# Gated delta-rule attention gated by a mixture-of-experts FFN, plus residual

A Trainium2 kernel in Tile, and a series of changes to it. Each change is traced through the code, then its result is given.

The kernel normalises `x`, computes decay, beta and routing rows into `rows_d`, and runs the FFN into `gate_d` with matmuls split into `F32R` high and low parts. For each of the 64 steps `(j, b)`, `keys` builds the key matrices and spills them to DRAM, and `substitute(j)` inverts the 32 × 32 diagonal blocks of a whole group on GpSimd. `fill(n)` prepares one step, with `merge` joining the blocks into `xt`, while `recur(n - 1)` runs the chunk recurrence of the step before and `finish` writes the output. These parts, `finish` apart, are Python generators, so the order of their yields sets the order of the code. Tile derives every semaphore and slot wait from that order, and the two `xts` and two `tfs` buffers alternate by step.

## The inputs

The reference program's inputs, by name, type and shape:

~~~text
L0_attn_hidden_states: float32 [4, 512, 256]
L0_attn_W_qkv: float32 [256, 8192]
L0_attn_W_z: float32 [256, 4096]
L0_attn_W_b: float32 [256, 32]
L0_attn_W_a: float32 [256, 32]
L0_attn_conv_w: float32 [8192, 4]
L0_attn_dt_bias: float32 [32]
L0_attn_A_log: float32 [32]
L0_attn_norm_w: float32 [128]
L0_attn_W_out: float32 [4096, 256]
L0_ffn_W_router: float32 [8, 256]
L0_ffn_W_sgate: float32 [1, 256]
L0_ffn_Ws_gate_up: float32 [256, 1408]
L0_ffn_Ws_down: float32 [704, 256]
L0_ffn_We_gate_up: float32 [8, 256, 352]
L0_ffn_We_down: float32 [8, 176, 256]
~~~

## The kernel

This version passes the check below.

~~~python
from collections import deque
from contextlib import ExitStack
import concourse.bass as bass
import concourse.tile as tile
from concourse import mybir
from concourse.masks import make_identity, make_lower_triangular, make_upper_triangular
from concourse._compat import with_exitstack
F32 = mybir.dt.float32
AF = mybir.ActivationFunctionType
ALU = mybir.AluOpType
AX = mybir.AxisListType
PSUM = bass.MemoryType.PSUM
P = 128
B, T, D = 4, 512, 256
NT = B * T // P
TB = T // P
KT = D // P
NK, NV = 16, 32
REP = NV // NK
DH = 128
CONV = 4
E, I_MOE, I_SH = 8, 176, 704
NS = 2 * NV + E + 1
M = REP * TB
Q = P // 32
PITCH = 32 * P + 32
LAG = 7
F32R = mybir.dt.float32r
DRAM = bass.MemoryType.DRAM
def bc(ap, n):
    return ap.unsqueeze(1).to_broadcast([ap.shape[0], n, ap.shape[1]])
def col(ap, m):
    return ap.unsqueeze(2).to_broadcast([ap.shape[0], ap.shape[1], m])
@with_exitstack
def gated_delta_ffn_kernel(
    ctx: ExitStack,
    tc: tile.TileContext,
    x, w_qkv, w_z, w_b, w_a, conv_w, dt_bias, a_log, norm_w, w_out,
    w_router, w_sgate, ws_gate_up, ws_down, we_gate_up, we_down,
    out,
):
    nc = tc.nc
    x_t = x.flatten_outer_dims().rearrange("(t p) d -> p t d", p=P)
    out_t = out.flatten_outer_dims().rearrange("(t p) d -> p t d", p=P)
    const = ctx.enter_context(tc.tile_pool(name="const", bufs=1))
    ps = ctx.enter_context(tc.tile_pool(name="ps", bufs=2, space=PSUM))
    dram = ctx.enter_context(tc.tile_pool(name="dram", bufs=1, space=DRAM))
    def bank(pool, tag, bufs):
        return pool.tile([P, 512], F32, tag=tag, bufs=bufs, name=f"ps_{tag}")
    def pj_bank():
        return bank(ps, "pj", 2)
    def mm_bank():
        return bank(ps, "mm", 2)
    def split(src, hi, lo):
        nc.scalar.copy(hi, src)
        nc.vector.tensor_tensor(lo, src, hi.bitcast(F32), ALU.subtract)
    def mm3(out_, lh, ll, rh, rl, start, stop):
        nc.tensor.matmul(out_, lhsT=lh, rhs=rh, start=start, stop=False)
        nc.tensor.matmul(out_, lhsT=lh, rhs=rl, start=False, stop=False)
        nc.tensor.matmul(out_, lhsT=ll, rhs=rh, start=False, stop=stop)
    ident4 = const.tile([P, TB, P], F32, name="ident4")
    for c in range(TB):
        make_identity(nc, ident4[:, c, :])
    ident = ident4[:, 0, :]
    xh = const.tile([P, KT, NT * P], F32R, name="xh")
    xl = const.tile([P, KT, NT * P], F32R, name="xl")
    acc = const.tile([P, NT, D], F32, name="acc")
    cw = const.tile([P, 64, CONV], F32, name="cw")
    nw = const.tile([P, 1], F32, name="nw")
    neg_eg = const.tile([P, NT, NV], F32, name="neg_eg")
    eg_rest = const.tile([P, NT, NV], F32, name="eg_rest")
    eg_all = const.tile([P, NT, NV], F32, name="eg_all")
    half = const.tile([P, 16], F32, name="half")
    nc.gpsimd.memset(half, 0.5)
    mhalf = const.tile([P, 16], F32, name="mhalf")
    nc.gpsimd.memset(mhalf, -0.5)
    xts = [const.tile([P, M, P], F32, name=f"xt{i}") for i in range(2)]
    tfs = [const.tile([P, M, 64], F32, name=f"tf{i}") for i in range(2)]
    for a in (*xts, *tfs):
        nc.gpsimd.memset(a, 0.0)
    NR = 3 * NV + E + 1
    rows_d = dram.tile([NR, NT * P], F32, name="rows_d")
    beta_d = dram.tile([NK, B, REP, T], F32, name="beta_d")
    gate_d = dram.tile([B, P, TB, D], F32, name="gate_d")
    phase = ExitStack()
    ps4 = phase.enter_context(tc.tile_pool(name="ps4", bufs=4, space=PSUM))
    def big_bank():
        return bank(ps4, "big", 4)
    with tc.tile_pool(name="pre", bufs=1) as pre, tc.tile_pool(name="pre2", bufs=2) as pre2:
        upper = pre.tile([P, P], F32, name="upper")
        make_upper_triangular(nc, upper, 1.0, diag=True)
        slow = pre.tile([P, P], F32, name="slow")
        make_lower_triangular(nc, slow, 1.0, diag=False)
        ones = pre.tile([P, P], F32, name="ones")
        nc.gpsimd.memset(ones, 1.0)
        before = pre.tile([P, E, E], F32, name="before")
        nc.gpsimd.memset(before, 1.0)
        nc.gpsimd.affine_select(
            out=before, in_=before, pattern=[[1, E], [-1, E]], compare_op=ALU.is_gt,
            fill=0.0, base=0, channel_multiplier=0,
        )
        eps_ln = pre.tile([P, 1], F32, name="eps_ln")
        nc.gpsimd.memset(eps_ln, 1e-5)
        wsm = pre.tile([P, KT, NS], F32, name="wsm")
        rs_rows = pre.tile([E + 1, D], F32, name="rs_rows")
        dtb = pre.tile([P, NV], F32, name="dtb")
        ea = pre.tile([P, NV], F32, name="ea")
        xbs = []
        for b in range(B):
            xb = pre.tile([P, TB, D], F32, name=f"xb{b}")
            nc.sync.dma_start(out=xb, in_=x_t[:, b * TB : (b + 1) * TB, :])
            xbs.append(xb)
        nc.scalar.dma_start(out=wsm[:, :, 0:NV], in_=w_b.rearrange("(k p) n -> p k n", p=P))
        nc.scalar.dma_start(out=wsm[:, :, NV : 2 * NV], in_=w_a.rearrange("(k p) n -> p k n", p=P))
        nc.scalar.dma_start(out=rs_rows[0:E, :], in_=w_router)
        nc.scalar.dma_start(out=rs_rows[E : E + 1, :], in_=w_sgate)
        nc.scalar.dma_start(out=dtb, in_=dt_bias.partition_broadcast(P))
        nc.scalar.dma_start(out=ea, in_=a_log.partition_broadcast(P))
        nc.scalar.dma_start(out=nw, in_=norm_w.unsqueeze(1))
        nc.scalar.dma_start(out=cw, in_=conv_w.rearrange("(c p) w -> p c w", p=P))
        pt = big_bank()
        for k in range(KT):
            nc.tensor.transpose(pt[:, k * 16 : k * 16 + E + 1], rs_rows[:, k * P : (k + 1) * P], ident[: E + 1, : E + 1])
        nc.vector.tensor_copy(
            wsm[:, :, 2 * NV : NS], pt[:, 0 : KT * 16].rearrange("p (k n) -> p k n", k=KT)[:, :, 0 : E + 1]
        )
        sm = pre.tile([P, NT, NS], F32, name="sm")
        for b in range(B):
            xb = xbs[b]
            st = pre2.tile([P, TB, 6], F32, name="st")
            mv = pre2.tile([P, TB, 2], F32, name="mv")
            for t in range(TB):
                nc.vector.bn_stats(st[:, t, :], xb[:, t, :])
                nc.vector.bn_aggr(mv[:, t, :], st[:, t, :])
            sd = pre2.tile([P, TB], F32, name="sd")
            nc.scalar.activation(sd, mv[:, :, 1], AF.Sqrt, bias=eps_ln)
            rstd = pre2.tile([P, TB], F32, name="rstd")
            nc.vector.reciprocal(rstd, sd)
            xn = pre2.tile([P, TB, D], F32, name="xn")
            for t in range(TB):
                nc.vector.tensor_scalar(
                    xn[:, t, :], xb[:, t, :], mv[:, t, 0:1], rstd[:, t : t + 1], ALU.subtract, ALU.mult
                )
            xnT = pre2.tile([P, KT, T], F32, name="xnT")
            for k in range(KT):
                pt = big_bank()
                for t in range(TB):
                    nc.tensor.transpose(pt[:, t * P : (t + 1) * P], xn[:, t, k * P : (k + 1) * P], ident)
                nc.scalar.copy(xnT[:, k, :], pt)
                tok = slice(b * T, (b + 1) * T)
                split(pt, xh[:, k, tok], xl[:, k, tok])
            pt = big_bank()
            for t in range(TB):
                for k in range(KT):
                    nc.tensor.matmul(
                        pt[:, t * P : t * P + NS], lhsT=xnT[:, k, t * P : (t + 1) * P], rhs=wsm[:, k, :],
                        start=(k == 0), stop=(k == KT - 1),
                    )
            nc.vector.tensor_copy(
                sm[:, b * TB : (b + 1) * TB, :], pt.rearrange("p (t n) -> p t n", t=TB)[:, :, 0:NS]
            )
        cols = pre.tile([P, NT, NR], F32, name="cols")
        nc.scalar.activation(cols[:, :, 0:NV], sm[:, :, 0:NV], AF.Sigmoid)
        nc.scalar.activation(cols[:, :, NR - 1], sm[:, :, NS - 1], AF.Sigmoid)
        nc.scalar.activation(ea, ea, AF.Exp)
        av = pre.tile([P, NT, NV], F32, name="av")
        nc.vector.tensor_tensor(av, sm[:, :, NV : 2 * NV], bc(dtb, NT), ALU.add)
        sp = pre.tile([P, NT, NV], F32, name="sp")
        nc.scalar.activation(sp, av, AF.Abs)
        nc.scalar.activation(sp, sp, AF.Exp, scale=-1.0)
        s1 = pre.tile([P, NT, NV], F32, name="s1")
        nc.vector.tensor_scalar(s1, sp, 2.0, None, ALU.add)
        nc.vector.reciprocal(s1, s1)
        nc.vector.tensor_tensor(s1, s1, sp, ALU.mult)
        s2 = pre.tile([P, NT, NV], F32, name="s2")
        nc.vector.tensor_tensor(s2, s1, s1, ALU.mult)
        nc.vector.tensor_scalar(sp, s2, 1.0 / 17.0, None, ALU.mult)
        for n in (15, 13, 11, 9, 7, 5, 3):
            nc.vector.scalar_tensor_tensor(sp, sp, 1.0 / n, s2, ALU.add, ALU.mult)
        nc.vector.scalar_tensor_tensor(sp, sp, 1.0, s1, ALU.add, ALU.mult)
        nc.vector.tensor_scalar(av, av, 0.0, None, ALU.max)
        nc.vector.scalar_tensor_tensor(sp, sp, 2.0, av, ALU.mult, ALU.add)
        g = pre.tile([P, NT, NV], F32, name="g")
        nc.vector.scalar_tensor_tensor(g, sp, -1.0, bc(ea, NT), ALU.mult, ALU.mult)
        nc.vector.tensor_scalar(g, g, -256.0, None, ALU.max)
        nc.scalar.activation(cols[:, :, NV : 2 * NV], g, AF.Exp)
        gf = g.rearrange("p t h -> p (t h)")
        eg = cols[:, :, 2 * NV : 3 * NV]
        for lhs, dst in ((upper, eg), (slow, eg_rest), (ones, eg_all)):
            pt = big_bank()
            nc.tensor.matmul(pt, lhsT=lhs, rhs=gf, start=True, stop=True)
            nc.scalar.activation(dst, pt.rearrange("p (t h) -> p t h", t=NT), AF.Exp)
        nc.vector.tensor_scalar(neg_eg, eg, -1.0, None, ALU.mult)
        lg = sm[:, :, 2 * NV : 2 * NV + E]
        mx = pre.tile([P, NT], F32, name="mx")
        nc.vector.tensor_reduce(mx, lg, AX.X, ALU.max)
        pr = pre.tile([P, NT, E], F32, name="pr")
        nc.vector.tensor_tensor(pr, lg, col(mx, E), ALU.subtract)
        nc.scalar.activation(pr, pr, AF.Exp)
        nc.vector.tensor_reduce(mx, pr, AX.X, ALU.add)
        nc.vector.reciprocal(mx, mx)
        nc.vector.tensor_tensor(pr, pr, col(mx, E), ALU.mult)
        rank = pre.tile([P, NT, E], F32, name="rank")
        for t in range(NT):
            mine, other = col(pr[:, t, :], E), bc(pr[:, t, :], E)
            tie = pre2.tile([P, E, E], F32, name="tie")
            nc.vector.tensor_tensor(tie, other, mine, ALU.is_equal)
            nc.vector.tensor_tensor(tie, tie, before, ALU.mult)
            gt = pre2.tile([P, E, E], F32, name="gt")
            nc.vector.tensor_tensor(gt, other, mine, ALU.is_gt)
            nc.vector.tensor_tensor(gt, gt, tie, ALU.add)
            nc.vector.tensor_reduce(rank[:, t, :], gt, AX.X, ALU.add)
        nc.vector.scalar_tensor_tensor(cols[:, :, 3 * NV : 3 * NV + E], rank, 2.0, pr, ALU.is_lt, ALU.mult)
        rows = pre.tile([NR, NT, P], F32, name="rows")
        for b in range(B):
            pt = big_bank()
            for t in range(TB):
                nc.tensor.transpose(pt[:NR, t * P : (t + 1) * P], cols[:, b * TB + t, :], ident)
            nc.scalar.copy(rows[:, b * TB : (b + 1) * TB, :], pt[:NR, :].rearrange("p (t n) -> p t n", t=TB))
        nc.vector.memset(rows[NV : 2 * NV, :, 0], 0.0)
        nc.sync.dma_start(out=rows_d, in_=rows.rearrange("p t n -> p (t n)"))
        for r in range(REP):
            nc.sync.dma_start(
                out=beta_d[:, :, r, :], in_=rows_d[r:NV:REP, :].rearrange("j (b t) -> j b t", b=B)
            )
    k_d = ctx.enter_context(tc.tile_pool(name="k_d", bufs=LAG + 4, space=DRAM))
    inv_d = ctx.enter_context(tc.tile_pool(name="inv_d", bufs=3, space=DRAM))
    wk_p = ctx.enter_context(tc.tile_pool(name="wk_p", bufs=2))
    kp = ctx.enter_context(tc.tile_pool(name="kp", bufs=2))
    sub = ctx.enter_context(tc.tile_pool(name="sub", bufs=1))
    def load(pool, src, n, name):
        raw = kp.tile([P, KT, n], F32, name="raw", tag="raw")
        nc.sync.dma_start(out=raw, in_=src.rearrange("(k p) n -> p k n", p=P))
        hi = pool.tile([P, KT, n], F32R, name=f"{name}h")
        lo = pool.tile([P, KT, n], F32R, name=f"{name}l")
        split(raw, hi, lo)
        return hi, lo
    def channels(w, cols_, ct, b, dst):
        tok = slice(b * T, (b + 1) * T)
        pm = pj_bank()
        for k in range(KT):
            mm3(
                pm, w[0][:, k, cols_], w[1][:, k, cols_], xh[:, k, tok], xl[:, k, tok],
                start=(k == 0), stop=(k == KT - 1),
            )
        nc.scalar.activation(dst, pm, AF.Copy, scale=cw[:, ct, CONV - 1 : CONV])
        for d in range(1, CONV):
            w_ = CONV - 1 - d
            nc.vector.scalar_tensor_tensor(
                dst[:, d:], pm[:, : T - d], cw[:, ct, w_ : w_ + 1], dst[:, d:], ALU.mult, ALU.add
            )
        nc.scalar.activation(dst, dst, AF.Silu)
    spilled, groups = {}, {}
    def keys(j, b):
        if b == 0:
            groups[j] = dict(
                wk=load(wk_p, w_qkv[:, (NK + j) * DH : (NK + j + 1) * DH], DH, "wk"),
                lb=sub.tile([P, 32, 32], F32, name="lb"),
            )
            groups[j]["beta"] = sub.tile([P, 32], F32, name="bb")
            nc.sync.dma_start(
                out=groups[j]["beta"], in_=beta_d[j].rearrange("b r (p t) -> (b r p) t", t=32)
            )
        gr = groups[j]
        abs_ = []
        for r in range(REP):
            a = kp.tile([P, T], F32, name="ab")
            nc.sync.dma_start(
                out=a, in_=rows_d[NV + REP * j + r, b * T : (b + 1) * T].partition_broadcast(P)
            )
            abs_.append(a)
        ke = kp.tile([P, 1 + REP, T], F32, name="ke")
        kT = ke[:, 0, :]
        channels(gr["wk"], slice(0, DH), NK + j, b, kT)
        yield
        pk = mm_bank()
        for c in range(TB):
            cs = slice(c * P, (c + 1) * P)
            nc.tensor.matmul(pk[:, cs], lhsT=kT[:, cs], rhs=kT[:, cs], start=True, stop=True)
        at = kp.tile([P, REP, T], F32, name="at")
        for r in range(REP):
            nc.vector.tensor_tensor_scan(
                ke[:, 1 + r, :], abs_[r], ident4.rearrange("p c t -> p (c t)"), 0.0, ALU.mult, ALU.add
            )
            nc.vector.tensor_tensor(at[:, r, :], pk, ke[:, 1 + r, :], ALU.mult)
        at_d = k_d.tile([M * Q * PITCH], F32, name="at_d")
        whole = at_d.rearrange("(m y) -> m y", m=M)[:, : P * P].rearrange("m (i t) -> i m t", i=P)
        nc.sync.dma_start(out=whole, in_=at.rearrange("p r (c t) -> p (r c) t", c=TB))
        ke_d = k_d.tile([P, (1 + REP) * T], F32, name="ke_d")
        nc.sync.dma_start(out=ke_d, in_=ke.rearrange("p n t -> p (n t)"))
        diag = at_d.rearrange("(p y) -> p y", y=PITCH)[:, : 32 * P].rearrange("p (i t) -> p i t", i=32)
        n = M * Q
        nc.sync.dma_start(out=gr["lb"][b * n : (b + 1) * n, :, :], in_=diag[:, :, 0:32])
        spilled[j, b] = dict(at=whole, ke=ke_d)
        if b == B - 1:
            pending.append(substitute(j))
        yield
    def substitute(j):
        gr = groups[j]
        lb, beta = gr["lb"], gr["beta"]
        w = sub.tile([P, 32, 32], F32, name="w")
        nn = sub.tile([P, 32], F32, name="nn")
        wd = w.rearrange("p t a -> p (t a)")[:, 0 : 32 * 32 : 33]
        ld = lb.rearrange("p i t -> p (i t)")[:, 0 : 32 * 32 : 33]
        nc.gpsimd.memset(w, 0.0)
        nc.vector.tensor_scalar(nn, ld, 1e-6, None, ALU.add)
        n_d = inv_d.tile([P, 32], F32, name="n_d")
        nc.sync.dma_start(out=n_d, in_=nn)
        rn = sub.tile([P, 32], F32, name="rn")
        nc.vector.reciprocal(rn, nn)
        cb = sub.tile([P, 32], F32, name="cb")
        nc.vector.tensor_tensor(cb, rn, beta, ALU.mult)
        nc.vector.tensor_copy(wd, cb)
        nc.gpsimd.tensor_tensor(lb, lb, bc(cb, 32), ALU.mult)
        n_r = sub.tile([B * M, P], F32, name="n_r")
        nc.sync.dma_start(out=n_r, in_=n_d.rearrange("(m q) t -> m (q t)", q=Q))
        pt = mm_bank()
        nc.tensor.transpose(pt[:, : B * M], n_r, ident[: B * M, : B * M])
        rk = wk_p.tile([P, B, TB], F32, name="rk")
        nc.vector.tensor_copy(rk, pt[:, : B * M].rearrange("p (b r c) -> p b r c", b=B, r=REP)[:, :, 0, :])
        nc.gpsimd.tensor_tensor(
            rk.rearrange("p b c -> p (b c)"), rk.rearrange("p b c -> p (b c)"), half, ALU.pow
        )
        gr["rk"] = rk
        yield
        for i in range(31):
            nt, na = 31 - i, i + 1
            tmp = sub.tile([P, 256], F32, name="tmp", bufs=2)
            tv = tmp[:, : nt * na].rearrange("p (t a) -> p t a", t=nt)
            nc.gpsimd.tensor_tensor(tv, col(lb[:, i, i + 1 :], na), bc(w[:, i, :na], nt), ALU.mult)
            nc.gpsimd.tensor_tensor(w[:, i + 1 :, :na], w[:, i + 1 :, :na], tv, ALU.subtract)
            yield
        w_d = inv_d.tile([P, 32 * 32], F32, name="w_d")
        nc.sync.dma_start(out=w_d, in_=w.rearrange("p t a -> p (t a)"))
        w2 = sub.tile([P, 32, 32], F32, name="w2")
        nc.vector.tensor_copy(w2, w.rearrange("p t a -> p a t"))
        w2_d = inv_d.tile([P, 32 * 32], F32, name="w2_d")
        nc.sync.dma_start(out=w2_d, in_=w2.rearrange("p a t -> p (a t)"))
        gr["w"], gr["w2"] = w_d, w2_d
        yield
    pending = []
    def work(n):
        for _ in range(n):
            if pending and next(pending[0], 0) == 0:
                pending.pop(0)
    def ffn():
        NE = E * I_MOE // P
        tiles = [(n * P, P) for n in range(NE)] + [(n, min(P, I_SH - n)) for n in range(0, I_SH, P)]
        with tc.tile_pool(name="ff", bufs=1) as ff, tc.tile_pool(name="ff2", bufs=2) as ff2:
            we = ff.tile([P, KT, 2, E * I_MOE], F32, name="we")
            ws = ff.tile([P, KT, 2, I_SH], F32, name="ws")
            wdn = ff.tile([P, len(tiles), D], F32, name="wdn")
            for k in range(KT):
                for u in range(2):
                    nc.sync.dma_start(
                        out=we[:, k, u, :].rearrange("p (e i) -> p e i", e=E),
                        in_=we_gate_up[:, k * P : (k + 1) * P, u * I_MOE : (u + 1) * I_MOE].rearrange("e p i -> p e i"),
                    )
            nc.sync.dma_start(
                out=wdn[:, 0:NE, :],
                in_=we_down.rearrange("e i d -> (e i) d").rearrange("(n p) d -> p n d", p=P),
            )
            for k in range(KT):
                nc.sync.dma_start(
                    out=ws[:, k, :, :],
                    in_=ws_gate_up[k * P : (k + 1) * P, :].rearrange("p (u i) -> p u i", u=2),
                )
            full = I_SH // P
            nc.sync.dma_start(
                out=wdn[:, NE : NE + full, :], in_=ws_down[: full * P, :].rearrange("(n p) d -> p n d", p=P)
            )
            nc.sync.dma_start(out=wdn[: I_SH - full * P, NE + full, :], in_=ws_down[full * P :, :])
            yield
            def down(n, m, pd2, hh, hl, dh, dl):
                for t in range(TB):
                    ts_ = slice(t * P, (t + 1) * P)
                    mm3(
                        pd2[t // 2][:, (t % 2) * D : (t % 2 + 1) * D],
                        hh[:m, ts_], hl[:m, ts_], dh[:m, :], dl[:m, :],
                        start=(n == 0 and t % 2 == 0), stop=(n == len(tiles) - 1 and t % 2 == 1),
                    )
            for b0 in range(0, B, 2):
                pds = [[big_bank(), big_bank()] for _ in range(2)]
                last = None
                for n, (c0, m) in enumerate(tiles):
                    raw = (we if n < NE else ws)[:, :, :, c0 : c0 + m]
                    uh = ff2.tile([P, KT, 2, P], F32R, name="uh")
                    ul = ff2.tile([P, KT, 2, P], F32R, name="ul")
                    split(raw, uh[:, :, :, :m], ul[:, :, :, :m])
                    dh = ff2.tile([P, D], F32R, name="dh")
                    dl = ff2.tile([P, D], F32R, name="dl")
                    split(wdn[:m, n, :], dh[:m, :], dl[:m, :])
                    cb = ff2.tile([P, 2, T], F32, name="cbr")
                    if n < NE:
                        p0 = 0
                        while p0 < m:
                            e = (c0 + p0) // I_MOE
                            p1 = min(m, (e + 1) * I_MOE - c0)
                            row = rows_d[3 * NV + e, b0 * T : (b0 + 2) * T]
                            nc.sync.dma_start(
                                out=cb[p0:p1, :, :].rearrange("p b t -> p (b t)"), in_=row.partition_broadcast(p1 - p0)
                            )
                            p0 = p1
                    else:
                        row = rows_d[NR - 1, b0 * T : (b0 + 2) * T]
                        nc.sync.dma_start(
                            out=cb[:m, :, :].rearrange("p b t -> p (b t)"), in_=row.partition_broadcast(m)
                        )
                    for i in range(2):
                        tok = slice((b0 + i) * T, (b0 + i + 1) * T)
                        pg, pu = pj_bank(), pj_bank()
                        for u, p_ in enumerate((pg, pu)):
                            for k in range(KT):
                                mm3(
                                    p_[:m, :], uh[:, k, u, :m], ul[:, k, u, :m], xh[:, k, tok], xl[:, k, tok],
                                    start=(k == 0), stop=(k == KT - 1),
                                )
                        sg = ff2.tile([P, T], F32, name="sg")
                        nc.scalar.activation(sg[:m, :], pg[:m, :], AF.Silu)
                        nc.gpsimd.tensor_tensor(sg[:m, :], sg[:m, :], cb[:m, i, :], ALU.mult)
                        h = ff2.tile([P, T], F32, name="h")
                        nc.vector.tensor_tensor(h[:m, :], pu[:m, :], sg[:m, :], ALU.mult)
                        hh = ff2.tile([P, T], F32R, name="hh")
                        hl = ff2.tile([P, T], F32R, name="hl")
                        split(h[:m, :], hh[:m, :], hl[:m, :])
                        if last:
                            down(*last)
                        last = (n, m, pds[i], hh, hl, dh, dl)
                        yield
                down(*last)
                for i in range(2):
                    for h_ in range(2):
                        gt = ff2.tile([P, 2, D], F32, name="gt")
                        nc.scalar.activation(gt.rearrange("p t d -> p (t d)"), pds[i][h_], AF.Silu)
                        nc.sync.dma_start(out=gate_d[b0 + i][:, 2 * h_ : 2 * h_ + 2, :], in_=gt)
    steps = [(j, b) for j in range(NK) for b in range(B)]
    def first_keys():
        for n in range(LAG):
            yield from keys(*steps[n])
    ahead = first_keys()
    next(ahead)
    for i, _ in enumerate(ffn()):
        if i % 3 == 0:
            next(ahead, None)
        work(1)
    for _ in ahead:
        work(2)
    while pending:
        work(1)
    phase.close()
    ps_c = ctx.enter_context(tc.tile_pool(name="ps_c", bufs=1, space=PSUM))
    wts = ctx.enter_context(tc.tile_pool(name="wts", bufs=2))
    mg = ctx.enter_context(tc.tile_pool(name="mg", bufs=1))
    cv = ctx.enter_context(tc.tile_pool(name="cv", bufs=2))
    rc = ctx.enter_context(tc.tile_pool(name="rc", bufs=2))
    halves = {}
    for tag, n in (("rec", 2), ("o", 1)):
        halves[tag] = deque()
        for i in range(n):
            t = ps_c.tile([P, 2, 256], F32, name=f"ps_{tag}{i}")
            halves[tag] += [t[:, 0, :], t[:, 1, :]]
    def half_bank(tag):
        halves[tag].rotate(-1)
        return halves[tag][-1]
    def rec_bank():
        return half_bank("rec")
    def o_bank():
        return half_bank("o")
    def mg_bank():
        return ps_c.tile([P, 512], F32, name="ps_mg", tag="mg")
    def load_group(j):
        gr = groups[j]
        gr["wq"] = load(wts, w_qkv[:, j * DH : (j + 1) * DH], DH, "wq")
        v0 = (2 * NK + REP * j) * DH
        gr["wv"] = load(wts, w_qkv[:, v0 : v0 + REP * DH], REP * DH, "wv")
        gr["wz"] = load(wts, w_z[:, j * REP * DH : (j + 1) * REP * DH], REP * DH, "wz")
        raw = kp.tile([P, REP, D], F32, name="raw", tag="raw")
        nc.sync.dma_start(
            out=raw, in_=w_out[j * REP * DH : (j + 1) * REP * DH, :].rearrange("(r p) d -> p r d", p=P)
        )
        wo = wts.tile([P, REP, D], F32, name="wo")
        nc.scalar.activation(wo, raw, AF.Copy, scale=nw)
        gr["wo"] = wo
    loaded = {}
    def fetch_inverse(n):
        j, b = steps[n]
        gr, tf = groups[j], tfs[n % 2]
        at = mg.tile([P, M, P], F32, name="at_m")
        nc.sync.dma_start(out=at, in_=spilled[j, b]["at"])
        w1 = gr["w"].rearrange("(b m q) (t a) -> b q t m a", b=B, m=M, t=32)
        for q in range(Q - 1):
            qs = slice(32 * q, 32 * q + 32)
            nc.sync.dma_start(out=tf[qs, :, 32 * (q % 2) : 32 * (q % 2) + 32], in_=w1[b, q])
        loaded.setdefault(n, {})["at"] = at
    def fetch_keys(n):
        j, b = steps[n]
        ke = cv.tile([P, 1 + REP, T], F32, name="ke2")
        nc.sync.dma_start(out=ke.rearrange("p n t -> p (n t)"), in_=spilled[j, b]["ke"])
        qe = cv.tile([P, REP, (TB - 1) * P], F32, name="qe")
        nc.sync.dma_start(
            out=qe,
            in_=rows_d[2 * NV + REP * j : 2 * NV + REP * (j + 1), b * T + P : (b + 1) * T].partition_broadcast(P),
        )
        loaded.setdefault(n, {}).update(ke=ke, qe=qe)
    def merge(n):
        xt, tf, at = xts[n % 2], tfs[n % 2], loaded[n]["at"]
        pb = mg_bank()
        py, px = pb[:, : M * 32], pb[:, M * 32 :]
        y = mg.tile([P, M, 32], F32, name="y")
        for a in (0, 64):
            lo, up = slice(a, a + 32), slice(a + 32, a + 64)
            for m in range(M):
                nc.tensor.matmul(
                    py[up, m * 32 : m * 32 + 32], lhsT=at[lo, m, up], rhs=tf[lo, m, 0:32], start=True, stop=True
                )
            nc.vector.tensor_scalar(y[up, :, :].rearrange("p m t -> p (m t)"), py[up, :], -1.0, None, ALU.mult)
        yield
        for a in (0, 64):
            lo, up = slice(a, a + 32), slice(a + 32, a + 64)
            for m in range(M):
                nc.tensor.matmul(
                    px[lo, m * 32 : m * 32 + 32], lhsT=y[up, m, :], rhs=xt[up, m, up], start=True, stop=True
                )
            nc.scalar.copy(xt[lo, :, up], px[lo, :].rearrange("p (m t) -> p m t", m=M))
        up = slice(32, 64)
        for m in range(M):
            nc.tensor.matmul(
                px[up, m * 32 : m * 32 + 32], lhsT=xt[up, m, up], rhs=y[up, m, :], start=True, stop=True
            )
        nc.scalar.copy(tf[up, :, 0:32], px[up, :].rearrange("p (m t) -> p m t", m=M))
        yield
        pb = mg_bank()
        for m in range(M):
            nc.tensor.matmul(
                pb[64:, m * 64 : m * 64 + 64], lhsT=at[0:64, m, 64:], rhs=tf[0:64, m, :], start=True, stop=True
            )
        y2 = mg.tile([P, M, 64], F32, name="y2")
        nc.scalar.activation(y2[64:, :, :].rearrange("p m t -> p (m t)"), pb[64:, :], AF.Copy, scale=-1.0)
        yield
        for m in range(M):
            nc.tensor.matmul(
                pb[0:64, m * 64 : m * 64 + 64], lhsT=y2[64:, m, :], rhs=xt[64:, m, 64:], start=True, stop=True
            )
        nc.scalar.copy(xt[0:64, :, 64:], pb[0:64, :].rearrange("p (m t) -> p m t", m=M))
        loaded[n]["xt"] = xt
        yield
    def fill(n):
        mine = n < len(steps)
        k_next = n + LAG - 1
        kg = keys(*steps[k_next]) if k_next < len(steps) else iter(())
        if not mine:
            for _ in kg:
                yield
            return
        j, b = steps[n]
        gr, t0 = groups[j], b * TB
        v = loaded[n]
        xt, w2 = xts[n % 2], gr["w2"].rearrange("(b m q) (i t) -> b q i m t", b=B, m=M, i=32)
        for q in range(Q):
            qs = slice(32 * q, 32 * q + 32)
            nc.sync.dma_start(out=xt[qs, :, qs], in_=w2[b, q])
        fetch_keys(n)
        ke, qe = v["ke"], v["qe"]
        kT = ke[:, 0, :]
        mr = merge(n)
        def transposed(src, cs_):
            pt = mm_bank()
            for c in cs_:
                nc.tensor.transpose(pt[:, c * P : (c + 1) * P], src[:, c * P : (c + 1) * P], ident)
            return pt
        qT = cv.tile([P, T], F32, name="qT")
        channels(gr["wq"], slice(0, DH), j, b, qT)
        yield
        vr = cv.tile([P, TB, REP, DH], F32, name="vr")
        vT = []
        for r in range(REP):
            a = cv.tile([P, T], F32, name="vT")
            channels(gr["wv"], slice(r * DH, (r + 1) * DH), 2 * NK + REP * j + r, b, a)
            vT.append(a)
            yield
            if r == 0:
                next(mr)
                yield
        pt = transposed(qT, range(TB))
        nq = cv.tile([P, TB], F32, name="nq")
        for c in range(TB):
            junk = cv.tile([P, DH], F32, name="junk")
            nc.scalar.activation(junk, pt[:, c * P : (c + 1) * P], AF.Square, accum_out=nq[:, c : c + 1])
        nc.vector.tensor_scalar(nq, nq, DH * 1e-6, DH * 1e-12, ALU.mult, ALU.add)
        for r in range(REP):
            nc.gpsimd.tensor_tensor(qe[:, r, :], qe[:, r, :], qT[:, P:], ALU.mult)
        yield
        next(mr)
        yield
        pq = mm_bank()
        for c in range(TB):
            cs = slice(c * P, (c + 1) * P)
            nc.tensor.matmul(pq[:, cs], lhsT=kT[:, cs], rhs=qT[:, cs], start=True, stop=True)
        for r in range(REP):
            nc.vector.tensor_tensor(ke[:, 1 + r, :], pq, ke[:, 1 + r, :], ALU.mult)
        yield
        next(mr)
        yield
        next(kg, None)
        yield
        for r in range(REP):
            pt = transposed(vT[r], range(TB))
            nc.vector.tensor_tensor(
                vr[:, :, r, :], pt.rearrange("p (c d) -> p c d", c=TB), col(gr["rk"][:, b, :], DH), ALU.mult
            )
            yield
        next(mr)
        if n + 1 < len(steps):
            fetch_inverse(n + 1)
        yield
        pt = transposed(kT, range(TB - 1))
        kte = cv.tile([P, REP, TB - 1, DH], F32, name="kte")
        for r in range(REP):
            nc.vector.tensor_tensor(
                kte[:, r, :, :], pt[:, : (TB - 1) * P].rearrange("p (c d) -> p c d", c=TB - 1),
                col(eg_rest[:, t0 : t0 + TB - 1, REP * j + r], DH), ALU.mult,
            )
        yield
        next(kg, None)
        yield
        zs = cv.tile([P, TB, REP * DH], F32, name="zs")
        for tp in range(TB // 2):
            pz = pj_bank()
            for t in range(2):
                tok = slice((t0 + 2 * tp + t) * P, (t0 + 2 * tp + t + 1) * P)
                for k in range(KT):
                    mm3(
                        pz[:, t * 256 : (t + 1) * 256], xh[:, k, tok], xl[:, k, tok], gr["wz"][0][:, k, :],
                        gr["wz"][1][:, k, :], start=(t == 0 and k == 0), stop=(t == 1 and k == KT - 1),
                    )
            nc.scalar.activation(zs[:, 2 * tp : 2 * tp + 2, :].rearrange("p t n -> p (t n)"), pz, AF.Silu)
            yield
        v.update(nq=nq, kte=kte, vr=vr, zs=zs)
    deferred = deque()
    def tail():
        if deferred:
            deferred.popleft()()
    def recur(n):
        j, b = steps[n]
        v = loaded.pop(n)
        t0, wo, xt = b * TB, groups[j]["wo"], v["xt"]
        heads = [REP * j + r for r in range(REP)]
        ke, zs, vr = v["ke"], v["zs"], v["vr"]
        def gated(c, po, rs):
            for r in range(REP):
                rd = slice(r * DH, (r + 1) * DH)
                nc.vector.scalar_tensor_tensor(
                    zs[:, c, rd], po[:, rd], rs[:, r : r + 1], zs[:, c, rd], ALU.mult, ALU.mult
                )
        def turn(c, ogT):
            pt = mm_bank()
            for i in range(2 * REP):
                nc.tensor.transpose(
                    pt[:, i * P : (i + 1) * P], zs[:, c - 1 + i // REP, (i % REP) * DH : (i % REP + 1) * DH], ident
                )
            nc.scalar.copy(ogT.rearrange("p n t -> p (n t)"), pt)
        def project(c, ogT):
            pp = mm_bank()
            for i in range(2 * REP):
                nc.tensor.matmul(
                    pp[:, (i // REP) * D : (i // REP + 1) * D], lhsT=ogT[:, i, :], rhs=wo[:, i % REP, :],
                    start=(i == 0), stop=(i == 2 * REP - 1),
                )
            dst = acc[:, t0 + c - 1 : t0 + c + 1, :].rearrange("p t d -> p (t d)")
            if j == 0:
                nc.vector.tensor_copy(dst, pp)
            else:
                nc.vector.tensor_tensor(dst, dst, pp, ALU.add)
            if j == NK - 1:
                finish(t0 + c - 1)
        st = None
        for c in range(TB):
            cs = slice(c * P, (c + 1) * P)
            tt = t0 + c
            if st is not None:
                pks = rec_bank()
                nc.tensor.matmul(
                    pks, lhsT=ke[:, 0, cs], rhs=st.rearrange("p r d -> p (r d)"), start=True, stop=True
                )
                for r, h in enumerate(heads):
                    nc.vector.scalar_tensor_tensor(
                        vr[:, c, r, :], pks[:, r * DH : (r + 1) * DH], neg_eg[:, tt, h : h + 1], vr[:, c, r, :],
                        ALU.mult, ALU.add,
                    )
                yield
            tail()
            yield
            pw = rec_bank()
            for r in range(REP):
                nc.tensor.matmul(
                    pw[:, r * DH : (r + 1) * DH], lhsT=xt[:, r * TB + c, :], rhs=vr[:, c, r, :], start=True, stop=True
                )
            y = rc.tile([P, REP, DH], F32, name="yy")
            nc.scalar.copy(y.rearrange("p r d -> p (r d)"), pw)
            yield
            tail()
            yield
            sn = None
            if c < TB - 1:
                pu = rec_bank()
                for r in range(REP):
                    nc.tensor.matmul(
                        pu[:, r * DH : (r + 1) * DH], lhsT=v["kte"][:, r, c, :], rhs=y[:, r, :], start=True, stop=True
                    )
                sn = rc.tile([P, REP, DH], F32, name="sn", bufs=3)
                if st is None:
                    nc.vector.tensor_copy(sn.rearrange("p r d -> p (r d)"), pu)
                else:
                    for r, h in enumerate(heads):
                        nc.vector.scalar_tensor_tensor(
                            sn[:, r, :], st[:, r, :], eg_all[:, tt, h : h + 1], pu[:, r * DH : (r + 1) * DH],
                            ALU.mult, ALU.add,
                        )
            po = o_bank()
            if st is not None:
                for r in range(REP):
                    nc.tensor.matmul(
                        po[:, r * DH : (r + 1) * DH], lhsT=v["qe"][:, r, (c - 1) * P : c * P], rhs=st[:, r, :],
                        start=(r == 0), stop=False,
                    )
            for r in range(REP):
                nc.tensor.matmul(
                    po[:, r * DH : (r + 1) * DH], lhsT=ke[:, 1 + r, cs], rhs=y[:, r, :],
                    start=(st is None and r == 0), stop=(r == REP - 1),
                )
            st = sn
            ss = rc.tile([P, REP], F32, name="ss")
            for r in range(REP):
                junk = rc.tile([P, DH], F32, name="junk2")
                nc.scalar.activation(junk, po[:, r * DH : (r + 1) * DH], AF.Square, accum_out=ss[:, r : r + 1])
            rs = rc.tile([P, REP], F32, name="rs")
            nc.vector.scalar_tensor_tensor(
                rs, ss, 1.0 / DH, v["nq"][:, c : c + 1].to_broadcast([P, REP]), ALU.mult, ALU.add
            )
            nc.gpsimd.tensor_tensor(rs, rs, mhalf[:, :REP], ALU.pow)
            deferred.append(lambda c=c, po=po, rs=rs: gated(c, po, rs))
            if c % 2 == 1:
                ogT = rc.tile([P, 2 * REP, P], F32, name="ogT")
                deferred.append(lambda c=c, ogT=ogT: turn(c, ogT))
                deferred.append(lambda c=c, ogT=ogT: project(c, ogT))
            yield
            tail()
            yield
    def finish(t):
        ts_ = slice(t, t + 2)
        both = kp.tile([P, 2, 2, D], F32, name="both", tag="at")
        xb, gb = both[:, 0, :, :], both[:, 1, :, :]
        nc.sync.dma_start(out=xb, in_=x_t[:, ts_, :])
        nc.sync.dma_start(out=gb, in_=gate_d[t // TB][:, t % TB : t % TB + 2, :])
        a = acc[:, ts_, :]
        nc.vector.tensor_tensor(a, a, gb, ALU.mult)
        nc.vector.tensor_tensor(xb, xb, a, ALU.add)
        nc.sync.dma_start(out=out_t[:, ts_, :], in_=xb)
    n_fill, n_recur = 19, 23
    load_group(0)
    fetch_inverse(0)
    for _ in fill(0):
        pass
    for n, (j, b) in enumerate(steps):
        if b == 1 and j + 1 < NK:
            load_group(j + 1)
        rec, done = recur(n), 0
        for i, _ in enumerate(fill(n + 1)):
            work(1)
            while done < (i + 1) * n_recur // n_fill:
                next(rec, None)
                done += 1
        for _ in rec:
            work(1)
    while deferred:
        tail()
_INS = [
    "L0_attn_hidden_states", "L0_attn_W_qkv", "L0_attn_W_z", "L0_attn_W_b", "L0_attn_W_a", "L0_attn_conv_w",
    "L0_attn_dt_bias", "L0_attn_A_log", "L0_attn_norm_w", "L0_attn_W_out", "L0_ffn_W_router", "L0_ffn_W_sgate",
    "L0_ffn_Ws_gate_up", "L0_ffn_Ws_down", "L0_ffn_We_gate_up", "L0_ffn_We_down",
]
_OUTS = [((B, T, D), "float32")]
def kernel(**inputs):
    import numpy as _np
    import concourse.bacc as _bacc
    from concourse.bass_utils import run_bass_kernel_spmd as _run
    nc = _bacc.Bacc("TRN2", target_bir_lowering=False, num_devices=1)
    arrays, args = {}, []
    for name in _INS:
        a = _np.ascontiguousarray(inputs[name])
        arrays[f"in_{name}_dram"] = a
        args.append(nc.dram_tensor(f"in_{name}_dram", a.shape, mybir.dt.from_np(a.dtype), kind="ExternalInput").ap())
    for i, (shape, dtype) in enumerate(_OUTS):
        dt = mybir.dt.from_np(_np.dtype(dtype))
        args.append(nc.dram_tensor(f"out_{i}_dram", shape, dt, kind="ExternalOutput").ap())
    with tile.TileContext(nc) as tc:
        gated_delta_ffn_kernel(tc, *args)
    r = _run(nc, [arrays], core_ids=[0])
    return r.results[0]["out_0_dram"]
~~~

## The check

Each version is built for the chip and then run in the instruction-level simulator with its race detector on. The run must end, and the outputs must be finite and agree with the reference within bounds. A version can fail by a data race (a PSUM bank conflict among them), a semaphore race, a deadlock, NaN or inf, wrong values, a read of memory that it has not written, or a refusal by the build. The simulator fills memory that was never written with NaN and refuses most reads of bytes that still belong to an earlier tile. Tile gives a tile its slot at its first write; tiles of one tag take their slots in the order in which the code first writes them, while other ready work may be reordered; a deadlock over slots is found when the kernel is built.

## Change 1, to the kernel above

~~~diff
--- before.py
+++ after.py
@@ -484,13 +484,17 @@
     loaded = {}
     def fetch_inverse(n):
         j, b = steps[n]
-        gr, tf = groups[j], tfs[n % 2]
+        gr, xt, tf = groups[j], xts[n % 2], tfs[n % 2]
         at = mg.tile([P, M, P], F32, name="at_m")
         nc.sync.dma_start(out=at, in_=spilled[j, b]["at"])
+        w2 = gr["w2"].rearrange("(b m q) (i t) -> b q i m t", b=B, m=M, i=32)
         w1 = gr["w"].rearrange("(b m q) (t a) -> b q t m a", b=B, m=M, t=32)
         for q in range(Q - 1):
             qs = slice(32 * q, 32 * q + 32)
             nc.sync.dma_start(out=tf[qs, :, 32 * (q % 2) : 32 * (q % 2) + 32], in_=w1[b, q])
+        for q in range(Q):
+            qs = slice(32 * q, 32 * q + 32)
+            nc.sync.dma_start(out=xt[qs, :, qs], in_=w2[b, q])
         loaded.setdefault(n, {})["at"] = at
     def fetch_keys(n):
         j, b = steps[n]
@@ -555,10 +559,6 @@
         j, b = steps[n]
         gr, t0 = groups[j], b * TB
         v = loaded[n]
-        xt, w2 = xts[n % 2], gr["w2"].rearrange("(b m q) (i t) -> b q i m t", b=B, m=M, i=32)
-        for q in range(Q):
-            qs = slice(32 * q, 32 * q + 32)
-            nc.sync.dma_start(out=xt[qs, :, qs], in_=w2[b, q])
         fetch_keys(n)
         ke, qe = v["ke"], v["qe"]
         kT = ke[:, 0, :]
@@ -748,9 +748,9 @@
             yield
     def finish(t):
         ts_ = slice(t, t + 2)
-        both = kp.tile([P, 2, 2, D], F32, name="both", tag="at")
-        xb, gb = both[:, 0, :, :], both[:, 1, :, :]
+        xb = rc.tile([P, 2, D], F32, name="xb")
         nc.sync.dma_start(out=xb, in_=x_t[:, ts_, :])
+        gb = rc.tile([P, 2, D], F32, name="gb")
         nc.sync.dma_start(out=gb, in_=gate_d[t // TB][:, t % TB : t % TB + 2, :])
         a = acc[:, ts_, :]
         nc.vector.tensor_tensor(a, a, gb, ALU.mult)
~~~

The change moves the loads of the diagonal blocks of `xt` from `fill` to `fetch_inverse`, and gives `finish` two `rc` tiles, `xb` and `gb`, in place of `both`. Two things are to be checked: whether `recur(n)` has made its last read of `xts[n % 2]` before `fetch_inverse(n + 2)` writes it, and whether `xb` and `gb` find room and free slots in `rc`.

`fill(n + 1)` runs beside `recur(n)` and calls `fetch_inverse(n + 2)` after its 11th yield, when `recur` has been resumed 11 × 23 // 19 = 13 times. The `pw` matmuls that read `xt` stand in resumes 2, 8, 14 and 20. Those of `c` = 2 and 3 therefore follow the new writes to `xts[n % 2]` and would read diagonal blocks of step `n + 2`. That is a fault of values, which would show in a run.

`rc` held `yy` 2,048 bytes per partition, `sn` 3,072, `junk2` 1,024, `ogT` 4,096 and `ss` with `rs` 128, together 10,368. `xb` and `gb` are 2,048 bytes each with two buffers, so `rc` grows by 8,192 to 18,560.

Open beside it are `const` 70,816, `wk_p` 4,224, `kp` 28,672, `sub` 15,360, `wts` 24,576, `mg` 7,168 and `cv` 50,240, in all 201,056. The Trainium skill, "SBUF — State Buffer", gives about 208 KiB usable, 212,992 bytes. Under 12,000 remain for 18,560, so `rc` cannot be placed and the build stops before anything runs.

Verdict: the build refuses it.

Result: the version was refused by the build.

~~~text
ValueError: Not enough space for pool "rc" with 18.125 kb per partition, max_allocated=0 in MemoryType.SB. There was 11.5 kb per partition left
  Pool allocated at kernel.py:455
  line 797, in kernel: gated_delta_ffn_kernel(tc, *args)
~~~

## Change 2, to the kernel above

~~~diff
--- before.py
+++ after.py
@@ -24,7 +24,8 @@
 M = REP * TB
 Q = P // 32
 PITCH = 32 * P + 32
-LAG = 7
+LAG = 8
+DELAY = 10
 F32R = mybir.dt.float32r
 DRAM = bass.MemoryType.DRAM
 def bc(ap, n):
@@ -289,15 +290,15 @@
         ke_d = k_d.tile([P, (1 + REP) * T], F32, name="ke_d")
         nc.sync.dma_start(out=ke_d, in_=ke.rearrange("p n t -> p (n t)"))
         diag = at_d.rearrange("(p y) -> p y", y=PITCH)[:, : 32 * P].rearrange("p (i t) -> p i t", i=32)
-        n = M * Q
-        nc.sync.dma_start(out=gr["lb"][b * n : (b + 1) * n, :, :], in_=diag[:, :, 0:32])
-        spilled[j, b] = dict(at=whole, ke=ke_d)
+        spilled[j, b] = dict(at=whole, diag=diag[:, :, 0:32], ke=ke_d)
         if b == B - 1:
             pending.append(substitute(j))
         yield
     def substitute(j):
         gr = groups[j]
         lb, beta = gr["lb"], gr["beta"]
+        for _ in range(DELAY):
+            yield
         w = sub.tile([P, 32, 32], F32, name="w")
         nn = sub.tile([P, 32], F32, name="nn")
         wd = w.rearrange("p t a -> p (t a)")[:, 0 : 32 * 32 : 33]
~~~

The change sets `LAG` to 8, delays `substitute` by ten yields, and replaces the load of `lb` in `keys` with a `diag` entry in `spilled`. Two things are to be checked: whether `first_keys` and `fill` together queue `substitute` once for each group, and whether every row of `lb` is written before `substitute` reads it.

`first_keys` runs steps 0 to 7, and step 7 is `(1, 3)`, which reaches `pending.append(substitute(j))`. `fill(0)` then has `k_next` = 0 + 8 - 1 = 7 and runs `keys(1, 3)` once more. `substitute(1)` is queued twice, the second time after `lb` has been scaled in place. This is a fault, but it lies after `phase.close()`, and the second place is reached earlier.

`substitute(0)` is queued at trip `i` = 18 of the `ffn` loop, idles for ten resumes and starts at `i` = 28. Its first access to `lb` is the read through `ld` in `nc.vector.tensor_scalar(nn, ld, 1e-6, None, ALU.add)`. The view `diag` now only goes into `spilled`. The one write left is `nc.gpsimd.tensor_tensor(lb, lb, bc(cb, 32), ALU.mult)`, which itself reads `lb` and needs `cb`, computed from `nn`.

All 128 rows are thus read before any write. `sub` opens after `pre` has closed, so these bytes hold what earlier tiles left. The simulator refuses the read, and a chip would invert those leftovers.

Verdict: it reads memory that it has not written, or goes out of bounds.

Result: the version read memory that it had not written, or went out of bounds.

~~~text
RuntimeError: Attempt to read data for sbuf tensor lb_548 (id: 104) accessed memory that's potentially conflicting with
  - av_340 (line 167, id: 60)
  - sp_342 (line 169, id: 61)
  - s1_345 (line 172, id: 62)
~~~

## Change 3, to the kernel above

~~~diff
--- before.py
+++ after.py
@@ -484,13 +484,17 @@
     loaded = {}
     def fetch_inverse(n):
         j, b = steps[n]
-        gr, tf = groups[j], tfs[n % 2]
+        gr, xt, tf = groups[j], xts[n % 2], tfs[n % 2]
         at = mg.tile([P, M, P], F32, name="at_m")
         nc.sync.dma_start(out=at, in_=spilled[j, b]["at"])
+        w2 = gr["w2"].rearrange("(b m q) (i t) -> b q i m t", b=B, m=M, i=32)
         w1 = gr["w"].rearrange("(b m q) (t a) -> b q t m a", b=B, m=M, t=32)
         for q in range(Q - 1):
             qs = slice(32 * q, 32 * q + 32)
             nc.sync.dma_start(out=tf[qs, :, 32 * (q % 2) : 32 * (q % 2) + 32], in_=w1[b, q])
+        for q in range(Q):
+            qs = slice(32 * q, 32 * q + 32)
+            nc.sync.dma_start(out=xt[qs, :, qs], in_=w2[b, q])
         loaded.setdefault(n, {})["at"] = at
     def fetch_keys(n):
         j, b = steps[n]
~~~

The change makes `fetch_inverse` load the diagonal blocks of `xt` from `w2`, while `fill` keeps its own load of the same blocks. Two things are to be checked: whether the second load in `fill` leaves `merge` with the same blocks in `xt`, and whether `recur(n)` has made its last read of `xts[n % 2]` before `fetch_inverse(n + 2)` writes it.

`fetch_inverse(n)` and `fill(n)` both copy `w2[b, q]` of the same `gr["w2"]` into `xt[qs, :, qs]` of the same `xts[n % 2]`. `fill(n)` issues its copy before `mr = merge(n)` is first resumed, and `recur(n - 2)`, the previous reader of that buffer, has been exhausted by `for _ in rec:`. The second copy puts the same values in the same place, so `merge(n)` finds the right blocks.

The new copy comes earlier. `fill(n + 1)` runs beside `recur(n)` and calls `fetch_inverse(n + 2)` after its 11th yield. By then the inner loop has resumed `recur` 11 × 23 // 19 = 13 times. `recur` yields five times for `c` = 0 and six times for each later chunk, so its `pw` matmuls on `xt[:, r * TB + c, :]` stand in resumes 2, 8, 14 and 20.

The matmuls of `c` = 2 and 3 therefore come after the copy in the code, and Tile makes them wait for it. They multiply by diagonal blocks of step `n + 2` beside off-diagonal blocks of step `n`. The last 256 tokens of a batch get wrong `y`, and so wrong output.

Verdict: it gives wrong values.

Result: the version gave wrong values.

~~~text
output 0 (4, 512, 256): relative error 1.384e-01 (under 2e-2 is asked for); farthest at (1, 402, 94): -502.14202880859375 for 476.81707763671875
~~~
